# Pairing the product evacuations in one PSUM bank, trimming the gather matrix, and moving the input normalisation from the Scalar engine to Pool

A Trainium2 kernel in raw Bass, reviewed for correctness before it was run.

## The reference

~~~python
import numpy as np
import jax
import jax.numpy as jnp
def _softmax(x, axis=-1):
    return jax.nn.softmax(x, axis=axis)
def _gelu(x):
    return jax.nn.gelu(x, approximate=True)
def _silu(x):
    return jax.nn.silu(x)
def _sigmoid(x):
    return jax.nn.sigmoid(x)
def _layernorm(x, axis=-1, eps=1e-05):
    m = jnp.mean(x, axis=axis, keepdims=True)
    v = jnp.var(x, axis=axis, keepdims=True)
    return (x - m) / jnp.sqrt(v + eps)
def _scatter_add(tgt, idx, src, axis=0):
    return tgt.at[idx].add(src)
def _segment_sum(src, seg, n):
    return jax.ops.segment_sum(src, seg, n)
kernel_name = 'mk_prb_d1_jaxref_r8_989fe9'
def setup_inputs(seed: int=0):
    np.random.seed(seed)
    _w = jnp.asarray
    def _L0_attn_setup():
        import jax, jax.numpy as jnp
        import numpy as np
        H = 16
        TOPK_RATIO = 0.05
        LN_EPS = 1e-05
        def _layernorm(t, gamma, beta):
            mu = t.mean(-1, keepdims=True)
            var = t.var(-1, keepdims=True)
            return (t - mu) * jax.lax.rsqrt(var + LN_EPS) * gamma + beta
        key = jax.random.key(seed)
        ks = jax.random.split(key, 4)
        B, N, C = (2, 256, 128)
        x = jax.random.normal(ks[0], (B, N, C), dtype=jnp.float32)
        Wqkv = jax.random.normal(ks[1], (3 * C, C), dtype=jnp.float32) * (1.0 / np.sqrt(C))
        Wproj = jax.random.normal(ks[2], (C, C), dtype=jnp.float32) * (1.0 / np.sqrt(C))
        return {'x': x, 'Wqkv': Wqkv, 'bqkv': jnp.zeros((3 * C,), jnp.float32), 'q_gamma': jnp.ones((C // H,), jnp.float32), 'q_beta': jnp.zeros((C // H,), jnp.float32), 'k_gamma': jnp.ones((C // H,), jnp.float32), 'k_beta': jnp.zeros((C // H,), jnp.float32), 'alpha': jnp.full((H,), 0.5, jnp.float32), 'Wproj': Wproj, 'bproj': jnp.zeros((C,), jnp.float32)}
    _L0_attn_in = _L0_attn_setup()
    def _L0_ffn_setup():
        import jax, jax.numpy as jnp
        import numpy as np
        NUM_OPS, B, T, D = (8, 8, 64, 128)
        key = jax.random.key(seed)
        k1, k2, k3, k4 = jax.random.split(key, 4)
        x = jax.random.normal(k1, (B, T, D), dtype=jnp.float32)
        W = jax.random.normal(k2, (NUM_OPS, D, D), dtype=jnp.float32) * 0.02
        b = jnp.zeros((NUM_OPS, D), dtype=jnp.float32)
        logits = 0.001 * jax.random.normal(k3, (NUM_OPS,), dtype=jnp.float32)
        u = jax.random.uniform(k4, (NUM_OPS,), dtype=jnp.float32, minval=1e-06, maxval=1.0 - 1e-06)
        return {'x': x, 'W': W, 'b': b, 'logits': logits, 'u': u}
    _L0_ffn_in = _L0_ffn_setup()
    _d = {'L0_attn_x': _L0_attn_in['x'], 'L0_attn_Wqkv': _L0_attn_in['Wqkv'], 'L0_attn_bqkv': _L0_attn_in['bqkv'], 'L0_attn_q_gamma': _L0_attn_in['q_gamma'], 'L0_attn_q_beta': _L0_attn_in['q_beta'], 'L0_attn_k_gamma': _L0_attn_in['k_gamma'], 'L0_attn_k_beta': _L0_attn_in['k_beta'], 'L0_attn_alpha': _L0_attn_in['alpha'], 'L0_attn_Wproj': _L0_attn_in['Wproj'], 'L0_attn_bproj': _L0_attn_in['bproj'], 'L0_ffn_W': _L0_ffn_in['W'], 'L0_ffn_b': _L0_ffn_in['b'], 'L0_ffn_logits': _L0_ffn_in['logits'], 'L0_ffn_u': _L0_ffn_in['u']}
    _x0 = _d['L0_attn_x']
    _d['L0_attn_x'] = jax.random.normal(jax.random.fold_in(jax.random.key(seed), 1), (32, 256, 128), dtype=_x0.dtype)
    del _x0
    return _d
def reference(L0_attn_x, L0_attn_Wqkv, L0_attn_bqkv, L0_attn_q_gamma, L0_attn_q_beta, L0_attn_k_gamma, L0_attn_k_beta, L0_attn_alpha, L0_attn_Wproj, L0_attn_bproj, L0_ffn_W, L0_ffn_b, L0_ffn_logits, L0_ffn_u):
    def _L0_attn_ref(x, Wqkv, bqkv, q_gamma, q_beta, k_gamma, k_beta, alpha, Wproj, bproj):
        import jax, jax.numpy as jnp
        import numpy as np
        H = 16
        TOPK_RATIO = 0.05
        LN_EPS = 1e-05
        def _layernorm(t, gamma, beta):
            mu = t.mean(-1, keepdims=True)
            var = t.var(-1, keepdims=True)
            return (t - mu) * jax.lax.rsqrt(var + LN_EPS) * gamma + beta
        B, N, C = x.shape
        D = C // H
        qkv = (x @ Wqkv.T + bqkv).reshape(B, N, 3, H, D).transpose(2, 0, 3, 1, 4)
        q, k, v = (qkv[0], qkv[1], qkv[2])
        q = _layernorm(q, q_gamma, q_beta)
        k = _layernorm(k, k_gamma, k_beta)
        scores = jnp.einsum('bhnd,bhmd->bhnm', q, k) / jnp.sqrt(jnp.float32(D))
        aw = jax.nn.softmax(scores, axis=-1)
        topk = max(1, int(N * TOPK_RATIO))
        kth = jax.lax.top_k(aw, topk)[0][..., -1:]
        mask = (aw >= kth).astype(aw.dtype)
        aws = aw * mask
        aws = aws / (aws.sum(-1, keepdims=True) + 1e-08)
        o_s = jnp.einsum('bhnm,bhmd->bhnd', aws, v)
        qf = jax.nn.softmax(q, axis=-1)
        kf = jax.nn.softmax(k, axis=-1)
        kv = jnp.einsum('bhnd,bhne->bhde', kf, v)
        z = jnp.einsum('bhnd,bhd->bhn', qf, kf.sum(axis=2))
        o_l = jnp.einsum('bhnd,bhde->bhne', qf, kv) / (z[..., None] + 1e-06)
        a = jax.nn.sigmoid(alpha).reshape(1, H, 1, 1)
        o = (a * o_s + (1.0 - a) * o_l).transpose(0, 2, 1, 3).reshape(B, N, C)
        return o @ Wproj.T + bproj
    def _L0_ffn_ref(x, W, b, logits, u):
        import jax, jax.numpy as jnp
        import numpy as np
        NUM_OPS, B, T, D = (8, 8, 64, 128)
        gumbel = -jnp.log(-jnp.log(u))
        idx = jnp.argmax(jax.nn.log_softmax(logits) + gumbel)
        out = jnp.einsum('btd,de->bte', x, W[idx]) + b[idx]
        return out
    x = L0_attn_x
    xn = _layernorm(x, axis=-1)
    x = x + _L0_attn_ref(xn, L0_attn_Wqkv, L0_attn_bqkv, L0_attn_q_gamma, L0_attn_q_beta, L0_attn_k_gamma, L0_attn_k_beta, L0_attn_alpha, L0_attn_Wproj, L0_attn_bproj) + _L0_ffn_ref(xn, L0_ffn_W, L0_ffn_b, L0_ffn_logits, L0_ffn_u)
    return x
_drawn_inputs = setup_inputs
def setup_inputs(seed=0):
    import zlib
    import numpy as np
    out = dict(_drawn_inputs(seed))
    spreads = {'L0_attn_bqkv': (0.0, 0.1),
     'L0_attn_q_gamma': (1.0, 0.2),
     'L0_attn_q_beta': (0.0, 0.1),
     'L0_attn_k_gamma': (1.0, 0.2),
     'L0_attn_k_beta': (0.0, 0.8),
     'L0_attn_alpha': (0.5, 0.6),
     'L0_attn_bproj': (0.0, 0.1),
     'L0_ffn_b': (0.0, 0.1)}
    factors = {}
    for name, (base, spread) in spreads.items():
        noise = np.random.default_rng([zlib.crc32(name.encode()), seed]).standard_normal(out[name].shape)
        drawn = base * np.exp(spread * noise) if base else spread * noise
        out[name] = jnp.asarray(drawn.astype(out[name].dtype))
    for name, factor in factors.items():
        out[name] = (out[name] * factor).astype(out[name].dtype)
    return out
~~~

## The kernel before

This version passed the check below.

Parts that the change does not touch are left out, as marked.

~~~python
from contextlib import ExitStack
import numpy as np
import concourse.bass as bass
from concourse import mybir
F32 = mybir.dt.float32
BF16 = mybir.dt.bfloat16
ALU = mybir.AluOpType
ACT = mybir.ActivationFunctionType
AX_X = mybir.AxisListType.X
P = 128
H = 16
D = 8
C = H * D
N = 256
NT = N // P
TOPK = max(1, int(N * 0.05))
LN_EPS = 1e-5
SUM_EPS = 1e-8
SHARE_MIN = 1e-20
Z_EPS = 1e-6
SIDE_SCALE = float(np.float32(D) ** -0.25)
UNITS = H // 2
TILES = 4
QUADS = H // 4
VW = 32
VA = D + 1
REMOVED = -1.0
HUGE = float(2 ** 40)
PARTS = 3
SLOTS = [(0, 0), (0, 1), (0, 2), (1, 0), (1, 1), (1, 2), (2, 0), (2, 1)]
SLOTS_OF = ((slice(0, 3), slice(3, 6), slice(6, 8)), (slice(0, 8, 3), slice(1, 8, 3), slice(2, 8, 3)))
ROWS = len(SLOTS) * D
POOL_TILES = (3, 2, 4, 3, 4, 3, 3, 2)
POOL_SUM = sum(POOL_TILES)
POOL_UPTO = tuple(sum(POOL_TILES[:v]) for v in range(UNITS + 1))
RING = 8
FIRST = 4
XRING = 4
STEPS = 5
GROUPS = 2 * NT * H
def wait(engine, semaphore, value):
    if isinstance(value, int) and value <= 0:
        return None
    return engine.wait_ge(semaphore, value)
def wait_alone(engine, semaphore, value, passed):
    w = wait(engine, semaphore, value)
    if w is not None:
        w.then_inc(passed, 1)
def build(nc, x, Wqkv, bqkv, q_gamma, q_beta, k_gamma, k_beta, alpha, Wproj, bproj, W, bW, logits, u, y):
    B = x.shape[0]
    OPS = W.shape[0]
# ... lines 52 to 55 left out
    scratch = nc.dram_tensor("part_slots", (2, H * ROWS, N), BF16, kind="Internal").ap()
    x_t = x.rearrange("b (t p) c -> b p t c", p=P)
    y_t = y.rearrange("b (t p) c -> b p t c", p=P)
    def exists(batch):
        return not isinstance(batch, int) or 0 <= batch < B
    with ExitStack() as ctx:
        def sb(name, shape, dt=F32):
            return ctx.enter_context(nc.sbuf_tensor(name, shape, dt))
        def ps(name, shape, dt=F32):
            return ctx.enter_context(nc.psum_tensor(name, shape, dt))
        def sem(name):
            return ctx.enter_context(nc.semaphore(name))
        ident = sb("ident", [P, P])
        minus_huge = sb("minus_huge", [P, P], BF16)
        minus_one = sb("minus_one", [P, P], BF16)
        gather = sb("gather", [P, P])
        eps_ident = sb("eps_ident", [P, P])
        own_head = sb("own_head", [P, H, VA])
        ones_row = sb("ones_row", [1, P])
        eps_row = sb("eps_row", [1, H, VA])
        w_in = sb("w_in", [P, 4, P])
        w_qk = sb("w_qk", [P, 2 * C])
        w_v = sb("w_v", [P, C])
        w_proj = sb("w_proj", [P, C])
        w_mean = sb("w_mean", [P, 2 * H])
        b_row = sb("b_row", [PARTS, 3 * C])
        b_mean = sb("b_mean", [PARTS, 2 * H])
        b_out = sb("b_out", [PARTS, C])
# ... lines 84 to 130 left out
        sums_rec, lin_rec, k_rec = (over_rec[:, i * NT * H:(i + 1) * NT * H] for i in range(3))
        lin = sb("lin", [P, 2, NT, C])
        x_res = sb("x_res", [P, NT, C])
        top = sb("top", [P, 2, TILES, 9])
        drop = sb("drop", [P, 2, TILES, 9])
        e8 = sb("e8", [P, 2, TILES, 8])
        next8 = sb("next8", [P, RING, TILES, 8])
        rest = sb("rest", [P, TILES, N])
        e = sb("e", [P, RING, TILES, N])
        below = sb("below", [P, RING, TILES, N], BF16)
        kept = sb("kept", [P, 4, 2, NT, N])
        z = sb("z", [P, 2, NT, H])
        oT = sb("oT", [P, 2, QUADS, N])
        o_sparse = sb("o_sparse", [P, NT, C])
        osT = sb("osT", [P, N])
        out_sb = sb("out_sb", [P, NT, C])
        score_ps = ps("score_ps", [P, 2, 2, NT, N])
        turn_ps = ps("turn_ps", [P, 2, NT, N])
        pv_ps = ps("pv_ps", [P, 512])
        work_ps = ps("work_ps", [P, 512])
        names = """wqk_loaded wvp_loaded bq_loaded gb_loaded gate_loaded ops_loaded even_x_loaded odd_x_loaded res_loaded y_stored
            pool_const pool_step gather_ready ident_ready setup_p setup_q gate_step
            wqk_copied w_vpT wvp_copied wqk_ready bqk_ready gb_ready gate_diff gate_logs mix_ready wv_ready bv_ready head_ready bout_ready
            scores_ready top_ready rest_ready next_ready drop_ready e8_ready waits_passed
            exp_done below_pool below_act turn_ready turn_copied pv_ready pv_copied
# ... lines 156 to 168 left out
        def _(sp):
            sp.dma_start(x_sb[:, 0], x_t[0]).then_inc(x_loaded[0], 16)
            sp.dma_start(b_row[:, :], bqkv.partition_broadcast(PARTS)).then_inc(s["bq_loaded"], 16)
            sp.dma_start(mix[:, 0, :], alpha.partition_broadcast(P)).then_inc(s["gate_loaded"], 16)
# ... lines 173 to 175 left out
            sp.dma_start(w_in[:, 3, :], Wproj).then_inc(s["wvp_loaded"], 16)
            sp.dma_start(x_sb[:, 1], x_t[1]).then_inc(x_loaded[1], 16)
            for i, (g_in, b_in) in enumerate(((q_gamma, q_beta), (k_gamma, k_beta))):
                sp.dma_start(gamma_in[:, i, :], g_in.partition_broadcast(P)).then_inc(s["gb_loaded"], 16)
# ... lines 180 to 183 left out
            def store(it):
                if exists(it - 2):
                    wait_alone(sp, s["y_ready"], it - 1, s["waits_passed"])
                    sp.dma_start(y_t[it - 2], out_sb[:]).then_inc(s["y_stored"], 16)
            def body(it, par, xr):
                nxt = 1 - par
                if exists(it + 3) and not (isinstance(it, int) and it < -1):
# ... lines 191 to 195 left out
                if exists(it + 1):
                    wait_alone(sp, s["first_loaded"], 32 * (it + 1), s["waits_passed"])
                    wait_alone(sp, s["slots_loaded"], 32 * (it + 1), s["waits_passed"])
                    for p in range(PARTS):
                        wait_alone(sp, s["part_ready"], PARTS * (it + 1) + p + 1, s["waits_passed"])
                        for side in range(2):
                            slots = SLOTS_OF[side][p]
                            n = len(range(len(SLOTS))[slots])
                            dst = scratch[side].rearrange("(c s) n -> c s n", c=C)[:, slots]
                            sp.dma_start(dst, part[:, p, side, :].unsqueeze(1).to_broadcast([P, n, N])).then_inc(
                                s["slots_written"], 16)
                    wait_alone(sp, s["slots_written"], 16 * 2 * PARTS * (it + 2), s["waits_passed"])
                    wait_alone(sp, s["scores_ready"], UNITS * it, s["waits_passed"])
                    for units, loaded in ((slice(0, FIRST), "first_loaded"), (slice(FIRST, UNITS), "slots_loaded")):
                        for side, dst in enumerate((q_slots, k_slots)):
                            sp.dma_start(dst[:, nxt, units],
                                         scratch[side].rearrange("(g p) n -> p g n", p=P)[:, units]).then_inc(
                                             s[loaded], 16)
                store(it)
# ... lines 215 to 217 left out
        def _(pool):
            def select(out, op, fill, base_, pattern, mult, n):
                pool.wait_ge(s["pool_step"], n)
                return nc.gpsimd.affine_select(out=out, in_=out, compare_op=op, fill=fill, base=base_,
                                               pattern=pattern, channel_multiplier=mult)
            nc.gpsimd.memset(ident[:], 0.0).then_inc(s["pool_step"], 1)
            select(ident[:], ALU.not_equal, 1.0, 0, [[-1, P]], 1, 1).then_inc(s["ident_ready"], 1)
            nc.gpsimd.memset(minus_huge[:], 0.0).then_inc(s["pool_step"], 1)
            nc.gpsimd.memset(own_head[:], 1.0).then_inc(s["pool_step"], 1)
            nc.gpsimd.memset(ones_row[:], 1.0).then_inc(s["pool_const"], 1)
            nc.gpsimd.memset(ones3[:], 1.0).then_inc(s["gather_ready"], 1)
            nc.gpsimd.memset(v_aug[:], 0.0).then_inc(s["pool_step"], 1)
            select(minus_huge[:], ALU.not_equal, -HUGE, 0, [[-1, P]], 1, 4).then_inc(s["pool_const"], 1)
            select(own_head[:], ALU.is_ge, 0.0, 0, [[-D, H], [0, VA]], 1, 4).then_inc(s["pool_step"], 1)
            select(own_head[:], ALU.is_ge, 0.0, D - 1, [[D, H], [0, VA]], -1, 5).then_inc(s["pool_const"], 1)
            for par in range(2):
                nc.gpsimd.memset(v_aug[:, par, :, :, D:VA], 1.0).then_inc(s["pool_const"], 1)
            nc.gpsimd.memset(top[:], 0.0).then_inc(s["pool_const"], 1)
            nc.gpsimd.memset(eps_row[:], 0.0).then_inc(s["pool_step"], 1)
            pool.wait_ge(s["pool_step"], 6)
            nc.gpsimd.memset(eps_row[:, :, D:VA], Z_EPS).then_inc(s["pool_const"], 1)
            nc.gpsimd.memset(gather[:], 0.0).then_inc(s["pool_step"], 1)
            nc.gpsimd.memset(minus_one[:], 0.0).then_inc(s["pool_step"], 1)
            used = gather[:, 0:4 * VA].rearrange("p (j e) -> p j e", e=VA)
            spare = gather[:, 4 * VA:].rearrange("p (j e) -> p j e", e=VW - VA)
            select(used, ALU.not_equal, 1.0, 0, [[-VW, 4], [-1, VA]], 1, 7).then_inc(s["gather_ready"], 1)
            select(spare, ALU.not_equal, 1.0, -VA, [[-VW, 4], [-1, VW - VA]], 1, 7).then_inc(s["gather_ready"], 1)
            select(minus_one[:], ALU.not_equal, -1.0, 0, [[-1, P]], 1, 8).then_inc(s["gather_ready"], 1)
            pool.wait_ge(s["pool_const"], 7)
            gb = gamma[:].rearrange("p a h d -> p (a h d)")
            bb = beta[:].rearrange("p a h d -> p (a h d)")
            def halves(ap):
                return ap.rearrange("p (t f) -> p t f", t=NT)
            def heads(ap):
                return ap.rearrange("p (g d) -> p g d", d=D)
            def spread(ap):
                return ap.unsqueeze(2).to_broadcast([P, NT * 2 * H, D])
            def refine(it):
                lo = 0 if exists(it + 1) else GROUPS
                hi = GROUPS + NT if exists(it + 2) else GROUPS
                n = STEPS * (it + 2)
                v, r, half, out = (rsqrt[:, i, lo:hi] for i in range(4))
                pool.wait_ge(s["rsqrt_ready"], 2 * (it + 3))
                nc.gpsimd.tensor_tensor(half, half, v, ALU.mult).then_inc(s["newton"], 1)
                wait_alone(pool, s["newton"], n + 1, s["waits_passed"])
                nc.gpsimd.tensor_scalar(half, half, -1.0, 1.5, ALU.mult, ALU.add).then_inc(s["newton"], 1)
                pool.wait_ge(s["newton"], n + 2)
                nc.gpsimd.tensor_tensor(out, r, half, ALU.mult).then_inc(s["newton"], 1)
            def shift(it):
                n = STEPS * (it + 2)
                pool.wait_ge(s["newton"], n + 3)
                nc.gpsimd.tensor_tensor(x_shift[:, 0], moments[:, GROUPS:, 0], rsqrt[:, 3, GROUPS:],
                                        ALU.mult).then_inc(s["newton"], 1)
                wait_alone(pool, s["newton"], n + 4, s["waits_passed"])
                nc.gpsimd.tensor_scalar(x_shift[:, 1], x_shift[:, 0], -1.0, None, ALU.mult).then_inc(s["newton"], 1)
            def normalise(it, n):
                if n == 0:
                    pool.wait_ge(s["raw_ready"], it + 2)
                    pool.wait_ge(s["newton"], STEPS * (it + 2) + 3)
                    nc.gpsimd.tensor_tensor(heads(qk_a[:]), heads(qk_raw[:]), spread(rsqrt[:, 3, 0:GROUPS]),
                                            ALU.mult).then_inc(s["n_step"], 1)
                else:
                    pool.wait_ge(s["n_step"], 2 * (it + 1) + n)
                    dst, src, other, op, done = (
                        (qk_b, qk_a, gb, ALU.mult, "n_step"), (qkn, qk_b, bb, ALU.add, "qkn_ready"))[n - 1]
# ... lines 283 to 319 left out
            def body(it, par, xr):
                nxt = 1 - par
                for u_ in range(UNITS):
# ... lines 323 to 325 left out
                    if exists(it):
                        q = u_ % 2
                        wait(pool, s["e8_ready"], g - 1)
                        wait_alone(pool, s["top_ready"], TILES * (g + 1), s["waits_passed"])
                        nc.gpsimd.tensor_tensor(drop[:, q], top[:, q], top[:, q, :, 1:2].to_broadcast(
                            [P, TILES, 9]), ALU.subtract).then_inc(s["drop_ready"], 1)
                    if u_ == 0 and it >= 0 and exists(it + 1):
                        pool.wait_ge(s["sq_ready"], it + 2)
                        src = qk_sq[:].rearrange("p (g d) -> p g d", d=D)
                        for i, (dst, w) in enumerate(((sq_half[:], 4), (sq_quarter[:], 2),
                                                      (moments[:, 0:GROUPS, 1:2], 1))):
                            if i:
                                pool.wait_ge(s["sq_step"], 2 * it + i)
                            nc.gpsimd.tensor_tensor(dst, src[:, :, 0:w], src[:, :, w:2 * w], ALU.add).then_inc(
                                s["sq_step" if i < 2 else "ss_ready"], 1)
                            src = dst
# ... lines 342 to 345 left out
                    if exists(it if u_ >= 2 else it - 1):
                        r = (u_ - 2) % RING
                        for t in range(POOL_TILES[r]):
                            wait_alone(pool, s["next_ready"], TILES * (g - 2) + t + 1, s["waits_passed"])
                            nc.gpsimd.tensor_scalar(below[:, r, t, :], e[:, r, t, :],
                                                    next8[:, r, t, TOPK - 9:TOPK - 8], None,
# ... lines 352 to 356 left out
                    if u_ == 3 and it >= 0 and exists(it + 1):
                        pool.wait_ge(s["dmax_ready"], it + 2)
                        nc.gpsimd.tensor_tensor(heads(d_sub[:]), heads(qkn[:]), spread(d_max[:]),
                                                ALU.subtract).then_inc(s["dsub_ready"], 1)
                    if u_ == 4 and it >= -1 and exists(it + 2):
                        shift(it)
                    if u_ == 0 and exists(it - 1):
                        pool.wait_ge(s["over_ready"], it + 1)
                        nc.gpsimd.tensor_tensor(lin[:, nxt].rearrange("p t (h d) -> p (t h) d", d=D),
                                                lin_raw[:, :, 0:D],
                                                lin_rec.unsqueeze(2).to_broadcast([P, NT * H, D]),
                                                ALU.mult).then_inc(s["lin_ready"], 1)
                    if u_ == 5 and exists(it + 1):
                        pool.wait_ge(s["dexp_ready"], it + 2)
                        src = qk_exp[:, nxt, :, 1, :].rearrange("p t (h d) -> p t h d", d=D)
                        for i, (dst, w) in enumerate(((k_half[:], 4), (k_quarter[:], 2),
                                                      (k_sum.unsqueeze(2), 1))):
                            if i:
                                pool.wait_ge(s["ksum_step"], 2 * (it + 1) + i)
                            dst = dst.rearrange("p (t h) w -> p t h w", t=NT)
                            nc.gpsimd.tensor_tensor(dst, src[:, :, :, 0:w], src[:, :, :, w:2 * w], ALU.add).then_inc(
                                s["ksum_step" if i < 2 else "ksum_ready"], 1)
                            src = dst
                    if u_ == 7 and exists(it + 1):
                        pool.wait_ge(s["over_ready"], it + 2)
                        pool.wait_ge(s["dexp_ready"], it + 2)
                        nc.gpsimd.tensor_tensor(k_feat[:].rearrange("p t (h d) -> p t h d", d=D),
                                                qk_exp[:, nxt, :, 1, :].rearrange("p t (h d) -> p t h d", d=D),
                                                k_rec.rearrange("p (t h) -> p t h", t=NT).unsqueeze(3).to_broadcast(
                                                    [P, NT, H, D]), ALU.mult).then_inc(s["feat_ready"], 1)
                    if u_ == 7 and exists(it - 1):
                        pool.wait_ge(s["over_ready"], it + 2)
                        nc.gpsimd.tensor_tensor(o_sparse[:].rearrange("p t (h d) -> p (t h) d", d=D),
                                                sums_sb[:, :, 0:D],
# ... lines 391 to 394 left out
        def _(dve):
# ... lines 396 to 400 left out
            def in_parts(row, cols):
# ... lines 402 to 411 left out
                return nc.vector.scalar_tensor_tensor(out=bias3[:, cols], in0=r2, scalar=own[2], in1=total,
                                                      op0=ALU.mult, op1=ALU.add)
            def newton(cols, n):
                v, r, half, out = (rsqrt[:, i, cols] for i in range(4))
                dve.wait_ge(s["rsqrt_ready"], 2 * (n // STEPS + 1))
# ... lines 417 to 584 left out
        def _(act):
# ... lines 586 to 624 left out
            def body(it, par, xr):
                nxt = 1 - par
                for u_ in range(UNITS):
# ... lines 628 to 634 left out
                    if u_ == 7 and it >= -1 and (exists(it + 1) or exists(it) or exists(it - 1)):
                        wait(act, s["lin_ready"], it)
                        act.wait_ge(s["over_logs"], it + 2)
                        lo, hi = over_range(it)
                        nc.scalar.activation(over_rec[:, lo:hi], over_log[:, lo:hi], ACT.Exp, scale=-1.0).then_inc(
                            s["over_ready"], 1)
                    if u_ == 1 and exists(it - 2):
                        act.wait_ge(s["w_osT"], it - 1)
                        nc.scalar.copy(osT[:], pv_ps[:, 0:N]).then_inc(s["osT_copied"], 1)
                    if u_ == 1 and (exists(it + 1) or exists(it + 2)):
                        rsqrt_steps(it)
                    if u_ == 3 and exists(it):
                        act.wait_ge(s["w_lin"], it + 1)
                        wait(act, s["lin_ready"], it)
                        nc.scalar.copy(lin_raw.rearrange("p g e -> p (g e)"), work_ps[:, 0:NT * H * VA]).then_inc(
                            s["lin_copied"], 1)
                    if u_ == 4 and exists(it + 1):
                        act.wait_ge(s["w_qkT"], it + 2)
                        wait(act, s["slots_written"], 16 * 2 * PARTS * (it + 1))
                        nc.scalar.copy(part[:, 0], work_ps[:].rearrange("p (a n) -> p a n", a=2)).then_inc(
                            s["part_ready"], 1)
                    if u_ == 6 and exists(it + 1):
# ... lines 657 to 660 left out
                    if exists(it):
                        act.wait_ge(s["drop_ready"], g + 1)
                        if u_ == 0:
                            wait(act, s["w_turn"], it - 1)
                        wait(act, s["turn_ready"], g - RING + 1)
                        for t in range(TILES):
                            nc.scalar.activation(e[:, u_ % RING, t, :], score_ps[:, u_ % 2, t // 2, t % 2, :], ACT.Exp,
                                                 bias=drop[:, u_ % 2, t, 0:1],
                                                 accum_out=z[:, par, t % 2, 2 * u_ + t // 2:2 * u_ + t // 2 + 1]
                                                 ).then_inc(s["exp_done"], 1)
                        nc.scalar.activation(e8[:, u_ % 2], drop[:, u_ % 2, :, 1:9], ACT.Exp).then_inc(s["e8_ready"], 1)
                    if exists(it if u_ >= 2 else it - 1):
                        r = (u_ - 2) % RING
                        act.wait_ge(s["next_ready"], TILES * (g - 1))
                        for t in range(POOL_TILES[r], TILES):
                            nc.scalar.activation(below[:, r, t, :], e[:, r, t, :], ACT.Relu, scale=-1.0,
                                                 bias=next8[:, r, t, TOPK - 9:TOPK - 8]).then_inc(s["below_act"], 1)
                    if u_ % 2 == 0 and exists(it if u_ >= 6 else it - 1):
                        act.wait_ge(s["pv_ready"], it * QUADS + (u_ - 6) // 2 + 1)
                        if u_ == 6:
                            wait(act, s["w_turn"], it - 1)
                        nc.scalar.copy(oT[:, par if u_ >= 6 else nxt, (u_ - 6) // 2 % 4], pv_ps[:, 0:N]).then_inc(
                            s["pv_copied"], 1)
                    if u_ == 5 and exists(it - 1):
                        act.wait_ge(s["w_turn"], it)
                        wait(act, s["osp_ready"], it - 1)
                        nc.scalar.copy(sums_sb.rearrange("p g e -> p (g e)"), pv_ps[:, 0:NT * H * VA]).then_inc(
                            s["sums_copied"], 1)
                    if u_ == 0 and exists(it):
                        act.wait_ge(s["w_qfT"], it + 1)
                        wait(act, s["w_lin"], it)
                        nc.scalar.copy(qfT[:], work_ps[:, 0:N]).then_inc(s["qfT_copied"], 1)
                    if u_ in (4, 5) and exists(it + 1):
                        p = u_ - 3
                        act.wait_ge(s["w_rest"], 2 * (it + 1) + p)
                        nc.scalar.copy(part[:, p], work_ps[:].rearrange("p (a n) -> p a n", a=2)).then_inc(
                            s["part_ready"], 1)
                    if u_ == (5 if it == -1 else 4) and exists(it + 1):
                        act.wait_ge(s["dsub_ready"], it + 2)
                        nc.scalar.activation(qk_exp[:, nxt].rearrange("p t a c -> p (t a c)"), d_sub[:], ACT.Exp,
                                             scale=1.0 / SIDE_SCALE).then_inc(s["dexp_ready"], 1)
                    if u_ == 3 and exists(it - 2):
                        act.wait_ge(s["w_out"], it - 1)
                        wait(act, s["y_stored"], 16 * (it - 2))
                        nc.scalar.copy(out_sb[:], pv_ps[:, 0:NT * C].rearrange("p (t c) -> p t c", t=NT)).then_inc(
                            s["y_ready"], 1)
                    if u_ == 5 and exists(it + 2):
                        act.wait_ge(s["newton"], STEPS * (it + 3))
                        wait(act, s["w_xT"], it + 3)
                        for t in range(NT):
                            nc.scalar.activation(xn[:, t], x_sb[:, par, t], ACT.Identity, scale=rsqrt[:, 3, GROUPS + t:GROUPS + t + 1],
                                                 bias=x_shift[:, 1, t:t + 1]).then_inc(s["xn_ready"], 1)
                    if u_ == 6 and it >= -1 and (exists(it + 1) or exists(it) or exists(it - 1)):
                        if exists(it + 1):
                            act.wait_ge(s["ksum_ready"], it + 2)
                        if exists(it):
                            act.wait_ge(s["lin_copied"], it + 1)
                        if exists(it - 1):
                            act.wait_ge(s["sums_copied"], it)
                        lo, hi = over_range(it)
                        nc.scalar.activation(over_log[:, lo:hi], over[:, lo:hi, D], ACT.Ln).then_inc(
                            s["over_logs"], 1)
                    if u_ == 6 and exists(it + 2):
                        act.wait_ge(s["w_xT"], it + 4)
                        nc.scalar.copy(xnT[:, (xr + 2) % XRING], work_ps[:, 0:N]).then_inc(s["xT_copied"], 1)
                    if u_ == 7 and exists(it + 2):
                        act.wait_ge(s["w_qk_ready"], it + 3)
                        nc.scalar.activation(qk_sq[:], work_ps[:], ACT.Square,
                                             scale=float(D ** -0.5)).then_inc(s["sq_ready"], 1)
                        wait(act, s["n_step"], 2 * (it + 2))
                        nc.scalar.copy(qk_raw[:], work_ps[:]).then_inc(s["raw_ready"], 1)
                    if (it, u_) == (-2, 7):
                        act.wait_ge(s["w_vpT"], 1)
                        nc.scalar.copy(w_v[:], pv_ps[:, 0:C])
                        nc.scalar.copy(w_proj[:], pv_ps[:, C:2 * C]).then_inc(s["wvp_copied"], 1)
            iterations(act, body)
        @block.tensor
        def _(pe):
# ... lines 739 to 741 left out
            for i in range(2):
                last = nc.tensor.transpose(work_ps[:, i * P:(i + 1) * P], w_in[:, i, :], ident[:])
            last.then_inc(s["w_xT"], 1)
            def body(it, par, xr):
                nxt = 1 - par
# ... lines 747 to 760 left out
                def turn(u_):
# ... lines 762 to 764 left out
                    pe.wait_ge(s["below_pool"], POOL_SUM * batch + POOL_UPTO[r + 1])
                    wait(pe, s["below_act"], (UNITS * TILES - POOL_SUM) * batch + TILES * (r + 1) - POOL_UPTO[r + 1])
                    wait(pe, s["turn_copied"], g2)
                    for hh in range(2):
                        for nt in range(NT):
                            t = 2 * hh + nt
                            for mc in range(NT):
                                dst = turn_ps[:, hh, mc, nt * P:(nt + 1) * P]
                                keys = slice(mc * P, (mc + 1) * P)
                                mm(dst, e[:, r, t, keys], ident[:], start=True, stop=False, is_transpose=True)
                                last = mm(dst, below[:, r, t, keys], minus_huge[:], start=False, stop=True)
                    last.then_inc(s["turn_ready"], 1)
                def product(u_):
                    quad = it * QUADS + (u_ - 6) // 2
                    side = par if u_ >= 6 else nxt
                    q = (u_ - 6) // 2 % 4
                    pe.wait_ge(s["turn_copied"], 2 * (quad + 1))
                    wait(pe, s["pv_copied"], quad)
                    if u_ == 6:
                        wait(pe, s["sums_copied"], it)
                    if u_ == 2 and exists(it - 2):
                        pe.wait_ge(s["osT_copied"], it - 1)
                    if u_ == 4 and exists(it - 2):
                        pe.wait_ge(s["y_ready"], it - 1)
                    for mc in range(NT):
                        for j in range(4):
                            v_ = 2 * q + j // 2
                            last = mm(pv_ps[32 * j:32 * (j + 1), 0:N], v_aug[:, side, mc, 4 * q + j, :],
                                      kept[:, v_ % 4, j % 2, mc, :], start=(mc == 0), stop=(mc == NT - 1),
                                      tile_position=(0, 32 * j))
                    last.then_inc(s["pv_ready"], 1)
                def sums():
                    pe.wait_ge(s["pv_copied"], QUADS * it)
                    for t in range(NT):
                        for q in range(QUADS):
                            at = (t * QUADS + q) * 4 * VA
                            mm(pv_ps[:, at:at + 4 * VA], oT[:, nxt, q, t * P:(t + 1) * P], gather[:, 0:4 * VA],
                               start=(t == 0 and q == 0), stop=False, skip_group_check=True)
                    if it == 1:
                        pe.wait_ge(s["eps_ready"], 1)
                    for t in range(NT):
                        over_t = pv_ps[:, t * H * VA:(t + 1) * H * VA].rearrange("p (h e) -> p h e", e=VA)[:, :, D]
                        last = mm(over_t, eps_ident[:], z[:, nxt, t, :], start=False, stop=True, skip_group_check=True)
                    last.then_inc(s["w_turn"], 1)
                def remainder(p):
                    pe.wait_ge(s["part_ready"], PARTS * (it + 1) + p + 1)
                    mm(work_ps[:], minus_one[:], part[:, p].rearrange("p a n -> p (a n)"), start=False,
                       stop=True, skip_group_check=True).then_inc(s["w_rest"], 1)
                def early(u_):
                    if u_ == 0 and exists(it):
                        pe.wait_ge(s["dexp_ready"], it + 1)
                        if exists(it + 1):
                            pe.wait_ge(s["raw_ready"], it + 2)
                        else:
                            pe.wait_ge(s["v_copied"], it + 1)
                        for t in range(NT):
                            last = nc.tensor.transpose(work_ps[:, t * P:(t + 1) * P], qk_exp[:, par, t, 0, :], ident[:])
                        last.then_inc(s["w_qfT"], 1)
                    if u_ == 1 and exists(it - 2):
                        pe.wait_ge(s["osp_ready"], it - 1)
                        pe.wait_ge(s["lin_ready"], it - 1)
                        pe.wait_ge(s["pv_copied"], QUADS * it - 2 if exists(it - 1) else QUADS * B)
                        for t in range(NT):
                            dst = pv_ps[:, t * P:(t + 1) * P]
                            mm(dst, o_sparse[:, t, :], ident[:], start=True, stop=False, is_transpose=True)
                            last = mm(dst, lin[:, par, t, :], ident[:], start=False, stop=True, is_transpose=True)
                        last.then_inc(s["w_osT"], 1)
                    if u_ == 3 and exists(it - 2):
                        pe.wait_ge(s["osT_copied"], it - 1)
                        pe.wait_ge(s["pv_copied"], QUADS * it - 1 if exists(it - 1) else QUADS * B)
                        pe.wait_ge(s["bout_ready"], 1)
                        pe.wait_ge(s["res_loaded"], 16 * (it - 1))
                        for t in range(NT):
                            dst = pv_ps[:, t * C:(t + 1) * C]
                            mm(dst, ident[:], x_res[:, t, :], start=True, stop=False)
                            mm(dst, xnT[:, (xr - 2) % XRING, t * P:(t + 1) * P], w_sel[:], start=False, stop=False)
                            mm(dst, ones3[:], bias3[:, 3 * C:4 * C], start=False, stop=False)
                            last = mm(dst, osT[:, t * P:(t + 1) * P], w_proj[:], start=False, stop=True)
                        last.then_inc(s["w_out"], 1)
                    if u_ == 5 and exists(it + 1):
                        remainder(1)
                    if u_ == 6 and exists(it + 1):
                        if it == -1:
                            pe.wait_ge(s["wv_ready"], 1)
                            pe.wait_ge(s["bv_ready"], 1)
                        pe.wait_ge(s["part_ready"], PARTS * (it + 2))
                        for t in range(NT):
                            dst = work_ps[:, t * C:(t + 1) * C]
                            mm(dst, xnT[:, (xr + 1) % XRING, t * P:(t + 1) * P], w_v[:], start=True, stop=False)
                            last = mm(dst, ones3[:], bias3[:, 2 * C:3 * C], start=False, stop=True)
                        last.then_inc(s["w_v_ready"], 1)
                    if u_ == 7 and exists(it + 2):
                        pe.wait_ge(s["xT_copied"], it + 4)
                        if it == -2:
                            pe.wait_ge(s["wqk_ready"], 1)
                            pe.wait_ge(s["pool_const"], 7)
                            pe.wait_ge(s["gather_ready"], 4)
                        for t in range(NT):
                            dst = work_ps[:, t * 2 * C:(t + 1) * 2 * C]
                            mm(dst, xnT[:, (xr + 2) % XRING, t * P:(t + 1) * P], w_qk[:], start=True, stop=False)
                            if it == -2 and t == 0:
                                pe.wait_ge(s["bqk_ready"], 1)
                            last = mm(dst, ones3[:], bias3[:, 0:2 * C], start=False, stop=True)
                        last.then_inc(s["w_qk_ready"], 1)
                def late(u_):
                    if u_ == 1 and exists(it):
                        pe.wait_ge(s["qfT_copied"], it + 1)
                        pe.wait_ge(s["feat_ready"], it + 1)
                        for t in range(NT):
# ... lines 874 to 884 left out
                    if u_ == 3 and exists(it + 1):
                        wait(pe, s["lin_copied"], it + 1)
                        pe.wait_ge(s["qkn_ready"], it + 2)
                        for side in range(2):
# ... lines 889 to 896 left out
                    if u_ == 6 and exists(it + 2):
                        pe.wait_ge(s["xn_ready"], NT * (it + 3))
                        wait(pe, s["v_copied"], it + 2)
                        wait(pe, s["xT_copied"], it + 3)
                        for t in range(NT):
                            last = nc.tensor.transpose(work_ps[:, t * P:(t + 1) * P], xn[:, t, :], ident[:])
                        last.then_inc(s["w_xT"], 1)
                def other_weights():
                    pe.wait_ge(s["wvp_loaded"], 16 * 2)
# ... lines 906 to 922 left out
_NAMES = ["L0_attn_x", "L0_attn_Wqkv", "L0_attn_bqkv", "L0_attn_q_gamma", "L0_attn_q_beta", "L0_attn_k_gamma",
          "L0_attn_k_beta", "L0_attn_alpha", "L0_attn_Wproj", "L0_attn_bproj", "L0_ffn_W", "L0_ffn_b",
          "L0_ffn_logits", "L0_ffn_u"]
def kernel(**inputs):
# ... lines 927 to 930 left out
    for name in _NAMES:
        a = np.ascontiguousarray(inputs[name])
        arrays[f"in_{name}"] = a
        args.append(nc.dram_tensor(f"in_{name}", a.shape, mybir.dt.from_np(a.dtype), kind="ExternalInput").ap())
    shape = arrays["in_L0_attn_x"].shape
    args.append(nc.dram_tensor("out_y", shape, F32, kind="ExternalOutput").ap())
# ... lines 937 to 940 left out
~~~

## The change

The change takes work off the Scalar engine. Two quads of the probability-value product now share the `pv_ps` bank, one per 256-column half, and one 512-column copy evacuates both, so a batch needs two copies instead of four. The scale-and-shift that forms `xn` moves to Pool from iteration -1 onwards, with ACT keeping only the first batch. `gather` shrinks to the 36 columns that `sums` reads, and semaphore targets and `oT` indexing follow.

~~~diff
--- before.py
+++ after.py
@@ -67,9 +67,9 @@
             return ctx.enter_context(nc.semaphore(name))
         ident = sb("ident", [P, P])
         minus_huge = sb("minus_huge", [P, P], BF16)
         minus_one = sb("minus_one", [P, P], BF16)
-        gather = sb("gather", [P, P])
+        gather = sb("gather", [P, 4 * VA])
         eps_ident = sb("eps_ident", [P, P])
         own_head = sb("own_head", [P, H, VA])
         ones_row = sb("ones_row", [1, P])
         eps_row = sb("eps_row", [1, H, VA])
@@ -139,9 +139,9 @@
         e = sb("e", [P, RING, TILES, N])
         below = sb("below", [P, RING, TILES, N], BF16)
         kept = sb("kept", [P, 4, 2, NT, N])
         z = sb("z", [P, 2, NT, H])
-        oT = sb("oT", [P, 2, QUADS, N])
+        oT = sb("oT", [P, 2, QUADS // 2, 2, N])
         o_sparse = sb("o_sparse", [P, NT, C])
         osT = sb("osT", [P, N])
         out_sb = sb("out_sb", [P, NT, C])
         score_ps = ps("score_ps", [P, 2, 2, NT, N])
@@ -237,12 +237,10 @@
             pool.wait_ge(s["pool_step"], 6)
             nc.gpsimd.memset(eps_row[:, :, D:VA], Z_EPS).then_inc(s["pool_const"], 1)
             nc.gpsimd.memset(gather[:], 0.0).then_inc(s["pool_step"], 1)
             nc.gpsimd.memset(minus_one[:], 0.0).then_inc(s["pool_step"], 1)
-            used = gather[:, 0:4 * VA].rearrange("p (j e) -> p j e", e=VA)
-            spare = gather[:, 4 * VA:].rearrange("p (j e) -> p j e", e=VW - VA)
+            used = gather[:].rearrange("p (j e) -> p j e", e=VA)
             select(used, ALU.not_equal, 1.0, 0, [[-VW, 4], [-1, VA]], 1, 7).then_inc(s["gather_ready"], 1)
-            select(spare, ALU.not_equal, 1.0, -VA, [[-VW, 4], [-1, VW - VA]], 1, 7).then_inc(s["gather_ready"], 1)
             select(minus_one[:], ALU.not_equal, -1.0, 0, [[-1, P]], 1, 8).then_inc(s["gather_ready"], 1)
             pool.wait_ge(s["pool_const"], 7)
             gb = gamma[:].rearrange("p a h d -> p (a h d)")
             bb = beta[:].rearrange("p a h d -> p (a h d)")
@@ -365,8 +363,14 @@
                         nc.gpsimd.tensor_tensor(lin[:, nxt].rearrange("p t (h d) -> p (t h) d", d=D),
                                                 lin_raw[:, :, 0:D],
                                                 lin_rec.unsqueeze(2).to_broadcast([P, NT * H, D]),
                                                 ALU.mult).then_inc(s["lin_ready"], 1)
+                    if u_ == 4 and it >= -1 and exists(it + 2):
+                        pool.wait_ge(s["newton"], STEPS * (it + 3))
+                        wait(pool, s["w_xT"], it + 3)
+                        for t in range(NT):
+                            nc.gpsimd.tensor_scalar(xn[:, t], x_sb[:, par, t], rsqrt[:, 3, GROUPS + t:GROUPS + t + 1],
+                                                    x_shift[:, 1, t:t + 1], ALU.mult, ALU.add).then_inc(s["xn_ready"], 1)
                     if u_ == 5 and exists(it + 1):
                         pool.wait_ge(s["dexp_ready"], it + 2)
                         src = qk_exp[:, nxt, :, 1, :].rearrange("p t (h d) -> p t h d", d=D)
                         for i, (dst, w) in enumerate(((k_half[:], 4), (k_quarter[:], 2),
@@ -674,13 +678,13 @@
                         act.wait_ge(s["next_ready"], TILES * (g - 1))
                         for t in range(POOL_TILES[r], TILES):
                             nc.scalar.activation(below[:, r, t, :], e[:, r, t, :], ACT.Relu, scale=-1.0,
                                                  bias=next8[:, r, t, TOPK - 9:TOPK - 8]).then_inc(s["below_act"], 1)
-                    if u_ % 2 == 0 and exists(it if u_ >= 6 else it - 1):
+                    if u_ in (0, 4) and exists(it - 1):
                         act.wait_ge(s["pv_ready"], it * QUADS + (u_ - 6) // 2 + 1)
-                        if u_ == 6:
-                            wait(act, s["w_turn"], it - 1)
-                        nc.scalar.copy(oT[:, par if u_ >= 6 else nxt, (u_ - 6) // 2 % 4], pv_ps[:, 0:N]).then_inc(
+                        if u_ == 0:
+                            wait(act, s["w_turn"], it - 2)
+                        nc.scalar.copy(oT[:, nxt, u_ // 4].rearrange("p a n -> p (a n)"), pv_ps[:]).then_inc(
                             s["pv_copied"], 1)
                     if u_ == 5 and exists(it - 1):
                         act.wait_ge(s["w_turn"], it)
                         wait(act, s["osp_ready"], it - 1)
@@ -703,11 +707,11 @@
                         act.wait_ge(s["w_out"], it - 1)
                         wait(act, s["y_stored"], 16 * (it - 2))
                         nc.scalar.copy(out_sb[:], pv_ps[:, 0:NT * C].rearrange("p (t c) -> p t c", t=NT)).then_inc(
                             s["y_ready"], 1)
-                    if u_ == 5 and exists(it + 2):
-                        act.wait_ge(s["newton"], STEPS * (it + 3))
-                        wait(act, s["w_xT"], it + 3)
+                    if u_ == 5 and it == -2:
+                        act.wait_ge(s["newton"], STEPS)
+                        act.wait_ge(s["w_xT"], 1)
                         for t in range(NT):
                             nc.scalar.activation(xn[:, t], x_sb[:, par, t], ACT.Identity, scale=rsqrt[:, 3, GROUPS + t:GROUPS + t + 1],
                                                  bias=x_shift[:, 1, t:t + 1]).then_inc(s["xn_ready"], 1)
                     if u_ == 6 and it >= -1 and (exists(it + 1) or exists(it) or exists(it - 1)):
@@ -777,29 +781,28 @@
                 def product(u_):
                     quad = it * QUADS + (u_ - 6) // 2
                     side = par if u_ >= 6 else nxt
                     q = (u_ - 6) // 2 % 4
+                    half = 1 - q % 2
                     pe.wait_ge(s["turn_copied"], 2 * (quad + 1))
-                    wait(pe, s["pv_copied"], quad)
+                    wait(pe, s["pv_copied"], quad // 2)
                     if u_ == 6:
                         wait(pe, s["sums_copied"], it)
-                    if u_ == 2 and exists(it - 2):
-                        pe.wait_ge(s["osT_copied"], it - 1)
                     if u_ == 4 and exists(it - 2):
                         pe.wait_ge(s["y_ready"], it - 1)
                     for mc in range(NT):
                         for j in range(4):
                             v_ = 2 * q + j // 2
-                            last = mm(pv_ps[32 * j:32 * (j + 1), 0:N], v_aug[:, side, mc, 4 * q + j, :],
+                            last = mm(pv_ps[32 * j:32 * (j + 1), half * N:(half + 1) * N], v_aug[:, side, mc, 4 * q + j, :],
                                       kept[:, v_ % 4, j % 2, mc, :], start=(mc == 0), stop=(mc == NT - 1),
                                       tile_position=(0, 32 * j))
                     last.then_inc(s["pv_ready"], 1)
                 def sums():
-                    pe.wait_ge(s["pv_copied"], QUADS * it)
+                    pe.wait_ge(s["pv_copied"], QUADS // 2 * it)
                     for t in range(NT):
                         for q in range(QUADS):
                             at = (t * QUADS + q) * 4 * VA
-                            mm(pv_ps[:, at:at + 4 * VA], oT[:, nxt, q, t * P:(t + 1) * P], gather[:, 0:4 * VA],
+                            mm(pv_ps[:, at:at + 4 * VA], oT[:, nxt, q // 2, 1 - q % 2, t * P:(t + 1) * P], gather[:],
                                start=(t == 0 and q == 0), stop=False, skip_group_check=True)
                     if it == 1:
                         pe.wait_ge(s["eps_ready"], 1)
                     for t in range(NT):
@@ -822,17 +825,16 @@
                         last.then_inc(s["w_qfT"], 1)
                     if u_ == 1 and exists(it - 2):
                         pe.wait_ge(s["osp_ready"], it - 1)
                         pe.wait_ge(s["lin_ready"], it - 1)
-                        pe.wait_ge(s["pv_copied"], QUADS * it - 2 if exists(it - 1) else QUADS * B)
+                        pe.wait_ge(s["pv_copied"], QUADS // 2 * it - 1 if exists(it - 1) else QUADS // 2 * B)
                         for t in range(NT):
                             dst = pv_ps[:, t * P:(t + 1) * P]
                             mm(dst, o_sparse[:, t, :], ident[:], start=True, stop=False, is_transpose=True)
                             last = mm(dst, lin[:, par, t, :], ident[:], start=False, stop=True, is_transpose=True)
                         last.then_inc(s["w_osT"], 1)
                     if u_ == 3 and exists(it - 2):
                         pe.wait_ge(s["osT_copied"], it - 1)
-                        pe.wait_ge(s["pv_copied"], QUADS * it - 1 if exists(it - 1) else QUADS * B)
                         pe.wait_ge(s["bout_ready"], 1)
                         pe.wait_ge(s["res_loaded"], 16 * (it - 1))
                         for t in range(NT):
                             dst = pv_ps[:, t * C:(t + 1) * C]
@@ -857,9 +859,9 @@
                         pe.wait_ge(s["xT_copied"], it + 4)
                         if it == -2:
                             pe.wait_ge(s["wqk_ready"], 1)
                             pe.wait_ge(s["pool_const"], 7)
-                            pe.wait_ge(s["gather_ready"], 4)
+                            pe.wait_ge(s["gather_ready"], 3)
                         for t in range(NT):
                             dst = work_ps[:, t * 2 * C:(t + 1) * 2 * C]
                             mm(dst, xnT[:, (xr + 2) % XRING, t * P:(t + 1) * P], w_qk[:], start=True, stop=False)
                             if it == -2 and t == 0:
~~~

## The check

The check is the build for the chip, then a run in the instruction-level simulator with its race detector on. The run must end, and the outputs must be finite and agree with the reference within bounds. The ways it can end:

A. it passes
B. a data race: two accesses to the same memory (SBUF, PSUM or DRAM) that nothing orders, a PSUM bank conflict among them
C. a semaphore race: a wait that different increments can meet, or an increment or clear that is not ordered with a wait and can change what the wait sees
D. deadlock or hang: instructions wait on each other for ever, whether the build finds the cycle, the simulator stops, or the run times out
E. NaN or inf turns up in an output or on the way
F. wrong values: finite, but they differ from the reference by more than the check allows
G. a read of memory that was never written or still holds another tile's data, or an access out of bounds
H. the build refuses the kernel: no space, an operand or instruction that the hardware rules do not allow, or a check of the builder such as low-precision accumulation
I. the chip stops the program with an error

## The review, before the run

**`pv_ps` columns.** `half = 1 - q % 2` sends q0 (u 6) and q2 (u 2) to columns 256:512, and q1 (u 0) and q3 (u 4) to 0:256. `w_osT` (u 1) and `w_out` (u 3) write 0:256 only, so q2 survives until the u 4 copy. `sums` writes 0:288 after that copy, and q0 waits for `sums_copied`. Later `start=True` matmuls clear the bank's written bits but keep the finished data. The Trainium skill's PSUM page says so, and the two-tile transposes already rely on it.

**Uninitialised reads.** The full-bank copy reads all 128 partitions of 256:512. `v_aug` is zeroed whole and the output slice is `32 * j:32 * (j + 1)`, so each product writes all 32 partitions of its quadrant. No NaN rows reach `oT`.

**`pv_copied` counts, two per batch.**
- The ACT copy at u 0 waits for `pv_ready` 4·it−2 (q0 and q1 of batch it−1). The copy at u 4 waits for 4·it.
- `product` waits for `quad // 2`. At u 6 that is 2·it, at u 0 2·it−2, at u 2 2·it−1 and at u 4 2·it−1. Each covers the last copy of the columns it overwrites.
- `sums` waits for 2·it. `w_osT` waits for 2·it−1, or 2B in the drain, which equals the total.
- No new wait points at a later step, so no cycle appears.

**`oT`.** The copy fills `[nxt, u_ // 4]` as (half, n), and `sums` reads `[nxt, q // 2, 1 - q % 2]`, which matches. The slot was last used by batch it−3, whose `sums` raises `w_turn` to it−2, the awaited value.

**`xn` on Pool.** `newton` ≥ 5(it+3) is reached by the second op of `shift`, issued earlier at the same u 4. `w_xT` ≥ it+3 protects the previous transpose. ACT at it = −2 waits for 5 and 1, the old values. `xn_ready` now has two incrementing engines. Pool's first increment follows `w_xT` ≥ 2, which follows PE's wait on ACT's two, so they are ordered.

The next write of `rsqrt` and `x_shift` is ordered through PE's transpose, ACT's `w_xT` wait at u 6 and then `rsqrt_ready`. The operands are `[P, 1]` fp32 scalars in the argument order Pool already uses. Rounding differs only at fp32 level.

**`gather`.** Three increments remain (`ones3`, `used`, `minus_one`) and the visible wait is now 3. `pool_step` numbers do not move, because `spare` never raised it.

**Least trusted: `product(2)`.** The wait on `osT_copied` is gone. ACT may still be copying `pv_ps[:, 0:N]` to `osT` while PE writes 256:512 of the same bank and quadrants. The skill's PSUM page counts disjoint columns of one bank × quadrant as a collision, so some other edge must order them.

The osT copy stands before the exps and `below` work in ACT's u 1. If scores run one unit ahead, PE's u 2 scores wait for unit 1's `exp_done`, which orders the copy if they stand before the product. If `turn` lags three units and precedes the product, it waits for unit 7's `below_act`, and `POOL_TILES[7] = 2` leaves ACT two tiles there. The stage spacing (exp 0, next 1, below 2, product 5) suits a turn lag of three. The PE driver loop is not shown, so this stays likely, not proved. A turn lag of four with no score look-ahead would leave the pair unordered.

At u 3, the dropped `pv_copied` wait is covered by `osT_copied` and the earlier `w_osT` wait. At u 4, `y_ready` remains.

**Build.** `quad // 2` may act on a loop-register expression. `n // STEPS` in `newton` suggests floor division is supported. SBUF use shrinks. Hidden waits on `gather_ready` 4 or on old `pv_copied` totals would hang, but none is visible.

Chances: A 0.64, B 0.19, C 0.02, D 0.04, E 0.01, F 0.03, G 0.02, H 0.04, I 0.01.

Forecast: A.

## The result

The version failed with a data race.

~~~text
PsumBankConflict: PSUM bank conflict (core 0): PE WRITE(pv_ps) and the earlier Activation READ(pv_ps) both use PSUM bank 6, partitions 0-31, and nothing orders them: the earlier instruction is Activation instruction #183 and engine PE is only synchronized with Activation instructions through #182. Two engines may not access one 2048-byte PSUM bank within the same 32-partition quadrant at the same time, reads included and whether or not their bytes overlap (here partitions 0-127 on Activation and 0-31 on PE): the bank is one single-ported RAM per partition and the hardware does not arbitrate. On trn2 the NEFF runs to completion and NRT reports TRAINIUM_NC_ERROR_TYPE_PSUM_COLLISION (NRT_EXEC_COMPLETED_WITH_ERR, code 1004), a colliding read can return corrupted data and a colliding Activation or DVE write is mostly dropped; measured for every pairing of a PE write, an Activation read or write and a DVE read or write in one block, clean across quadrants and across banks. Order the two with a semaphore wait, or put them on different banks. (neuron-cc's scheduler fences such pairs, in a pass concourse does not run; Tile serializes the accesses to each PSUM bank.)
Prior Instruction I-12701 : ACT TensorCopy wait:S[w_osT]>=1 out=[dt.float32@osT_set:[[256, 128], [1, 256]]] in=[dt.float32@pv_ps_set:[[512, 128], [1, 256]]]  update:S[osT_copied]++1
Current Instruction I-17746 :  PE Matmult wait:S[pv_copied]>=3 out=[dt.float32@pv_ps_set+256:[[512, 32], [1, 256]]] in=[dt.float32@kept_set:[[4096, 128], [1, 256]], dt.float32@v_aug_set+1280:[[2048, 128], [1, 32]]] start_tensor_calc=True stop_tensor_calc=False tile_size=(128, 32) tile_position=(0, 0) 
~~~

## The repair

A later version passed the same check. Against the failing version:

~~~diff
--- before.py
+++ after.py
@@ -781,18 +781,20 @@
                 def product(u_):
                     quad = it * QUADS + (u_ - 6) // 2
                     side = par if u_ >= 6 else nxt
                     q = (u_ - 6) // 2 % 4
                     half = 1 - q % 2
                     pe.wait_ge(s["turn_copied"], 2 * (quad + 1))
                     wait(pe, s["pv_copied"], quad // 2)
                     if u_ == 6:
                         wait(pe, s["sums_copied"], it)
+                    if u_ == 2 and exists(it - 2):
+                        pe.wait_ge(s["osT_copied"], it - 1)
                     if u_ == 4 and exists(it - 2):
                         pe.wait_ge(s["y_ready"], it - 1)
                     for mc in range(NT):
                         for j in range(4):
                             v_ = 2 * q + j // 2
                             last = mm(pv_ps[32 * j:32 * (j + 1), half * N:(half + 1) * N], v_aug[:, side, mc, 4 * q + j, :],
                                       kept[:, v_ % 4, j % 2, mc, :], start=(mc == 0), stop=(mc == NT - 1),
                                       tile_position=(0, 32 * j))
                     last.then_inc(s["pv_ready"], 1)
~~~

## Why

**The fault.** The change deletes two lines from `product`: `if u_ == 2 and exists(it - 2):` and `pe.wait_ge(s["osT_copied"], it - 1)`. The same edit moves q2's output from columns 0:256 to 256:512, through `half * N:(half + 1) * N`. After that move PE no longer overwrites the bytes that ACT reads in `nc.scalar.copy(osT[:], pv_ps[:, 0:N])`. But `pv_ps` is `[P, 512]` fp32, which is 2048 bytes per partition and so one bank. The byte overlap is gone; the bank conflict is not.

**Decoding the message.**
- The PE matmul waits for `pv_copied` ≥ 3. `quad // 2` is 3 at `it = 2`, `u_ = 2`, where quad is 2·4 − 2 = 6.
- The stationary offset `v_aug_set+1280`, with a row of 2048, is 1024 + 256: side 1, mc 0, head 8. That is q = 2, j = 0, the first matmul of `product(2)`, on partitions 0-31.
- The ACT copy waits for `w_osT` ≥ 1. That is `it - 1` at `it = 2`, `u_ = 1`, the first trip on which `exists(it - 2)` holds.

**Order of events.** In its unit 1, PE writes the transposes into columns 0:256 and raises `w_osT`. ACT may then start its copy, and PE goes on to `product(2)`. As the message shows, none of the PE waits on the way reaches the copy (the lines 628 to 634, the lines 762 to 764 of `turn` and the driver are left out):
- `pv_copied` ≥ 3 is raised by ACT's copy at `u_ == 0`.
- `qfT_copied` ≥ `it + 1`, in `late`, is raised by the last visible ACT operation of unit 0.
- `turn_copied` ≥ 14 needs units 0 to 5 of batch 1; the line that raises it is left out.

The next visible wait on `osT_copied` is in `early` at `u_ == 3`, after `product(2)`. The message agrees: the copy is instruction #183, and PE is synchronised only through #182. What #182 is cannot be read off the print, since lines 628 to 634 are left out.

**The repair.** It restores the two deleted lines and nothing else. At `it = 2` PE waits for `osT_copied` ≥ 1, which is exactly the increment on the copy it would collide with. This cures the fault: a real semaphore orders the read before the write. The copy's own wait is for `w_osT`, which PE raises in unit 1, before `product(2)`, and the repaired version passed the check.

The rest of the change stayed as it was and passed: the paired copies, the new `oT` layout, the smaller `gather`, `xn` on Pool, and the removed `pv_copied` wait at `u_ == 3`.

**Not settled.** The driver that places scores and `turn` around `product` is left out. The run shows only that no order in it joins PE to the copy before `product(2)`; it does not give the turn lag or the score look-ahead. Moving the paired products to another bank was not run; the printed PSUM tensors (`score_ps` four banks, `turn_ps` two, `pv_ps` and `work_ps` one each) already fill all eight, so it would mean sharing a bank with other work.

## On a chip

Yes, whenever the two overlap in time: the Trainium skill's PSUM page reports that a TensorE write and a ScalarE read in one bank and quadrant raise `PSUM_COLLISION`, even at disjoint columns, and that colliding reads mostly return wrong data. Here that could corrupt `osT`, and from it the output. Whether the timing on a chip makes them overlap was not run.

## The review in hindsight

The review named the exact pair and the exact rule: "ACT may still be copying `pv_ps[:, 0:N]` to `osT` while PE writes 256:512 of the same bank and quadrants." It then chose A, giving B 0.19.

The step that went wrong is the weight put on two suppositions: "If scores run one unit ahead, PE's u 2 scores wait for unit 1's `exp_done`", together with "The stage spacing (exp 0, next 1, below 2, product 5) suits a turn lag of three." Both rest on an order that no visible line states, and the second was taken as likely because it seemed to suit the spacing. The review also stated the order that would leave the pair unordered: a turn lag of four with no score look-ahead.

The visible waits could have been counted instead. `pv_copied` ≥ 3 and `qfT_copied` both stop at ACT's unit 0, and the copy is in unit 1. Of the waits whose reach the printed lines fix, the only one that got to it before `product(2)` was the one being deleted. An open suspicion with no closing line should have outweighed a guess at hidden code.

Its other findings, on counts, `oT`, `gather` and `xn`, were left unchanged by the repair, which passed.

## What to carry to other kernels

When an edit moves a PSUM write to other columns and drops a wait because the bytes no longer overlap, check again by bank and 32-partition quadrant: disjoint columns of one bank and quadrant still conflict between engines. For each removed wait, list the waits that remain before the instruction and work out how far along the other engine each one reaches. If none reaches the earlier access, keep the wait, or use another bank and check that bank's other users in the same way.
